# A change to a kernel

A Trainium2 kernel in raw Bass for eight cores. Each change is traced through the code before it is run; then its result is given, and at the end why.

## The inputs

From the reference program:

~~~python
kernel_name = 'mk_decoder_postln_d2_seqx_r8_bf7d46'
~~~

The reference program's inputs, by name, type and shape, before any split over the cores:

~~~text
x: float32 [32, 128, 128]
ctx_1024: float32 [32, 128, 128]
fside_BxSx4_0: float32 [32, 128, 4]
L0_attn_Wq: float32 [128, 128]
L0_attn_bq: float32 [128]
L0_attn_Wk: float32 [32, 128]
L0_attn_bk: float32 [32]
L0_attn_Wv: float32 [32, 128]
L0_attn_bv: float32 [32]
L0_attn_Wo: float32 [128, 128]
L0_attn_bo: float32 [128]
L0_xattn_Wq: float32 [128, 1024]
L0_xattn_Wk: float32 [128, 1024]
L0_xattn_Wv: float32 [128, 1024]
L0_xattn_Wo: float32 [1024, 128]
L0_ffn_switch_w: float32 [128, 8]
L0_ffn_switch_b: float32 [8]
L0_ffn_w1: float32 [8, 128, 512]
L0_ffn_b1: float32 [8, 512]
L0_ffn_w2: float32 [8, 512, 128]
L0_ffn_b2: float32 [8, 128]
L1_attn_w_qkv: float32 [3072, 128]
L1_attn_w_out: float32 [128, 1024]
L1_attn_b_out: float32 [128]
L1_xattn_Wq: float32 [1024, 128]
L1_xattn_bq: float32 [1024]
L1_xattn_Wk: float32 [1024, 128]
L1_xattn_bk: float32 [1024]
L1_xattn_Wv: float32 [1024, 128]
L1_xattn_bv: float32 [1024]
L1_xattn_Wo: float32 [128, 1024]
L1_xattn_bo: float32 [128]
L1_xattn_Wg: float32 [16, 8]
L1_xattn_bg: float32 [16]
L1_ffn_router_w: float32 [128, 8]
L1_ffn_router_b: float32 [8]
L1_ffn_w1: float32 [8, 128, 512]
L1_ffn_b1: float32 [8, 512]
L1_ffn_w2: float32 [8, 512, 128]
L1_ffn_b2: float32 [8, 128]
~~~

## The kernel

This version passes the check below. Parts that the changes do not touch are left out, as marked.

~~~python
from contextlib import ExitStack
import numpy as np
import concourse.bass as bass
from concourse import mybir
F32 = mybir.dt.float32
BF16 = mybir.dt.bfloat16
F32R = mybir.dt.float32r
ALU = mybir.AluOpType
ACT = mybir.ActivationFunctionType
AX = mybir.AxisListType
NCORES = 8
NB = 32 // NCORES
S = 128
D = 128
H = 16
G = 4
HG = H // G
# ... lines 18 to 24 left out
CLIP = 1e-6
# ... lines 26 to 59 left out
class Core:
    def __init__(self, nc, stack, dram):
# ... lines 62 to 66 left out
        self.bank = [stack.enter_context(nc.psum_tensor(f"bank{i}", [128, 512], F32)) for i in range(8)]
# ... lines 68 to 92 left out
        self.shifted_mem = self.sb("shifted_mem", [128, 2, HG * S])
        self.probs_mem = self.sb("probs_mem", [128, G, HG * S])
        self.probsT_mem = self.sb("probsT_mem", [128, HG, S])
# ... lines 96 to 104 left out
    def sb(self, name, shape, dt=F32, stack=None):
        return (stack or self.stack).enter_context(self.nc.sbuf_tensor(name, shape, dt))
# ... lines 107 to 116 left out
def value_weights(core, layer, old_read=()):
    def scalar(act):
        def quarter(k, g):
            if g == 2 * (1 - layer):
# ... lines 121 to 123 left out
                act.activation(core.wv_high[:, :], core.lev_w[2], ACT.Copy).then_inc(core.s_wvh, 1)
# ... lines 125 to 146 left out
class Geometry:
# ... lines 148 to 152 left out
    def __init__(self, core, emb, scratch):
# ... lines 154 to 162 left out
        self.boxes = part(BOXES)
# ... lines 164 to 180 left out
    def load(self, sp):
        sp.dma_start(self.boxes, self.dram["boxes_wide"]).then_inc(self.s_in, 16)
# ... lines 183 to 187 left out
    def pair(self, t, q):
        return t[:, q * self.W:(q + 1) * self.W]
    def by_pairs(self, t, q, r0, r1):
        return self.pair(t, q)[r0:r1].rearrange("p (n m) -> p n m", n=self.NJ)
    def grid(self, t, q, r0, r1):
        return t[r0:r1, q * S:(q + 1) * S].rearrange("p (a n) -> p a n", a=1).broadcast_to([r1 - r0, self.NJ, S])
    def columns(self, t, q, r0, r1):
        return t[r0:r1, q * self.NJ:(q + 1) * self.NJ].rearrange("p (n a) -> p n a", a=1)\
            .broadcast_to([r1 - r0, self.NJ, S])
    def gpsimd(self, pool):
        K, pos = self.K, self.pos
        def prepare():
# ... lines 200 to 204 left out
            pool.tensor_scalar(self.size, self.size, 1.0, 1.0, ALU.mult, ALU.add)
            pool.tensor_scalar(self.size_j, self.size_j, 1.0, 1.0, ALU.mult, ALU.add).then_inc(self.s_pre, 1)
# ... lines 207 to 209 left out
            pool.tensor_scalar(lo[0:K], lo[0:K], 0.5, 0.0, ALU.mult, ALU.add)
            pool.tensor_scalar(lo_j[0:K], lo_j[0:K], 0.5, 0.0, ALU.mult, ALU.add).then_inc(self.s_pre, 1)
        def distance(q):
# ... lines 213 to 218 left out
            pool.tensor_tensor(t, t, self.grid(self.size, q, 0, K), ALU.mult).then_inc(self.s_dist, 1)
        def angle(q, part):
            t, m, off, n = self.pair(pos, q), self.pair(self.turns, q), self.pair(self.off, q), 7 * q
            if part == 0:
                pool.wait_ge(self.s_log, 2)
                pool.wait_ge(self.s_diff, q + 1)
                pool.tensor_scalar(t, t, 100.0, 0.0, ALU.mult, ALU.add).then_inc(self.s_ang, 1)
                pool.wait_ge(self.s_ang, n + 1)
                pool.tensor_scalar(m, t, float(1 / (2 * np.pi)), MAGIC, ALU.mult, ALU.add).then_inc(self.s_ang, 1)
                pool.wait_ge(self.s_ang, n + 2)
                pool.tensor_scalar(m, m, 1.0, -MAGIC, ALU.mult, ALU.add).then_inc(self.s_ang, 1)
            else:
                for step, turn in enumerate((TWO_PI_HI, TWO_PI_LO)):
                    pool.wait_ge(self.s_ang, n + 3 + 2 * step)
                    pool.tensor_scalar(off, m, -turn, 0.0, ALU.mult, ALU.add).then_inc(self.s_ang, 1)
# ... lines 234 to 245 left out
    def vector(self, v):
        K, pos = self.K, self.pos
        def floor(q):
            t = self.pair(pos, q)[0:K]
            v.wait_ge(self.s_dist, 2 * q + 2)
            v.scalar_tensor_tensor(out=t, in0=t, scalar=-1.0, in1=t, op0=ALU.mult, op1=ALU.max)\
# ... lines 252 to 258 left out
        def bound(q):
            t = self.pair(pos, q)
# ... lines 261 to 263 left out
            v.scalar_tensor_tensor(out=self.pair(self.cosines, q), in0=t, scalar=-1.0, in1=t, op0=ALU.mult,
# ... lines 265 to 277 left out
    def scalar(self, act):
        K = self.K
        def logs():
# ... lines 281 to 285 left out
            act.preload_act_table(ACT.Exp)
        def quarter(k, g):
# ... lines 288 to 292 left out
            elif (k, g) == COSINE_AT:
                act.activation(self.cosines, self.cosines, ACT.Sin, bias=self.quarter_turn[:, :], scale=-1.0)\
# ... lines 295 to 297 left out
class Tail:
    def __init__(self, core, st, name, bank, bias=None, router=None, x_ready=None, b0=0, done=0):
        self.core, self.bank, self.bias, self.router, self.x_ready = core, bank, bias, router, x_ready
        self.b0, self.done = b0, done
        self.steps = 3 + (bias is not None)
        sb = lambda n, shape: core.sb(f"{name}{b0}_{n}", shape, stack=st)
# ... lines 304 to 323 left out
    def residual(self, v, b):
# ... lines 325 to 332 left out
        if self.bias is not None:
            v.tensor_tensor(self.res[:, :], self.res[:, :], self.bias, ALU.add).then_inc(self.res_step, 1)
# ... lines 335 to 345 left out
    def normalise(self, v, b):
        v.wait_ge(self.rstd_ready, b + 1)
        v.tensor_scalar(self.tokens(self.core.x_all, b), self.res[:, :], self.mv[:, 0:1], self.rstd[:, 0:1],
                        ALU.subtract, ALU.mult).then_inc(self.xn_ready, 1)
# ... lines 350 to 352 left out
    def move_xT(self, act, b, bank):
        act.wait_ge(self.x_turned, b + 1)
        act.activation(self.tokens(self.core.xT_all, b), bank, ACT.Copy).then_inc(self.x_moved, 1)
# ... lines 356 to 365 left out
        pe.wait_ge(self.x_moved, b + 1)
        pe.wait_ge(self.logits_moved, b + 1)
class Phase:
    def __init__(self, tensor=None, scalar=None, vector=None, gpsimd=None):
        self.tensor, self.scalar, self.vector, self.gpsimd = tensor, scalar, vector, gpsimd
def rope_phase(core, st, scratch):
    dram = core.dram
    HD, VW = 8, 32
    sb = lambda n, shape: core.sb(f"rope_{n}", shape, stack=st)
    sem = lambda n: core.sem(f"rope_{n}")
# ... lines 376 to 382 stand in the diff
    top = sb("top", [128, 2, HG])
    ctx = sb("ctx", [128, 2, H, HD])
    ctxT = sb("ctxT", [128, S])
    first = sb("first", [128, 2 * 192 + 2 * HD])
    wqkv, bqkv = first[:, 0:192], first[:, 192:384]
    cos, sin = first[:, 384:384 + HD], first[:, 384 + HD:384 + 2 * HD]
    out_w = sb("out_w", [128, 2 * D])
    wo, bias = out_w[:, 0:D], out_w[:, D:2 * D]
    z = sb("z", [128, 192])
# ... lines 392 to 395 left out
    raw = sb("raw", [128, HG, S])
# ... lines 397 to 399 left out
    s_prj = [sem("projected0"), sem("projected1")]
    s_mov = [sem("moved0"), sem("moved1")]
# ... lines 402 to 404 left out
    s_scores = sem("scores_ready")
    s_top = sem("top_ready")
    s_exp = sem("exp_ready")
    s_turn = sem("probs_turned")
# ... lines 409 to 417 left out
    tail = Tail(core, st, "rope", bank_t, bias[:, :], None, lambda b: (core.s_x, 16 * X_LOADS))
    core.take_banks(0, bank0=(s_exp, G * NB), bank1=(s_exp, G * NB), bank2=(s_pT, G * NB), bank3=(s_raw, NB),
                    bank4=(s_mov[0], 2 * NB), bank5=(s_mov[1], NB), bank6=(s_cTm, NB), bank7=(tail.x_moved, NB))
# ... lines 421 to 428 left out
    def tensor(pe):
        def project(b, part):
            if part == 0:
                if b > 0:
                    pe.wait_ge(s_mov[0], 2 * b)
                pe.matmul(bank_j[0][:, 0:192], core.xT_all[:, b * S:(b + 1) * S], wqkv[:, :],
                          start=True, stop=True).then_inc(s_prj[0], 1)
            if part == 2:
                pe.wait_ge(s_pad, b + 1)
                if b > 0:
                    pe.wait_ge(s_mov[1], b)
                for r in range(4):
                    mm = pe.transpose(bank_j[1][:, r * S:(r + 1) * S],
                                      qpad[:, 4 * r:4 * r + 4, :].rearrange("p h d -> p (h d)"), core.ident[:, :])
                mm.then_inc(s_prj[1], 1)
# ... lines 444 to 460 stand in the diff
                mm = pe.transpose(bank_p[:, g * S:(g + 1) * S], probs[:, i, g, :], core.ident[:, :])
            mm.then_inc(s_turn, 1)
        def weigh_values(b):
            pe.wait_ge(s_pT, HG * (b + 1))
            if b > 0:
                pe.wait_ge(s_raw, b)
            pe.wait_ge(s_val, b + 1)
            for g in range(G):
                mm = pe.matmul(bank_o[32 * g:32 * g + 32, :], val[:, b % 2, g, :],
                               probsT[:, g, :, :].rearrange("p i n -> p (i n)"), start=True, stop=True)
            mm.then_inc(s_ctx, 1)
        def turn_back(b):
# ... lines 473 to 475 left out
            for i in range(HG):
# ... lines 477 to 490 left out
        def warm(n):
            zero = kT[:, 1, :, :].rearrange("p g n -> p (g n)").bitcast(BF16)
            for _ in range(n):
                pe.matmul(bank_o[:, :], zero[:, 0:128], zero[:, 0:512], start=True, stop=True)
        def quarter(k, g):
            if k == -1:
                if g == 0:
                    pe.wait_ge(s_ones, 1)
                    warm(5)
                    pe.wait_ge(s_w, 16 * FIRST_LOADS)
                    pe.wait_ge(s_ones, 4)
                project(0, g)
                if g in (0, 2):
                    warm(5)
# ... lines 505 to 512 stand in the diff
                turn_context(k - 2)
            if g == 2 and 0 <= k - 1 < NB:
                weigh_values(k - 1)
            if g == 1 and 2 <= k < NB + 2:
                project_out(k - 2)
            if g >= 2 and k < NB:
                turn_probs(k, g - 2)
            elif g < 2 and 0 <= k - 1 < NB:
                turn_probs(k - 1, g + 2)
# ... lines 522 to 526 left out
    def vector(v):
        def rotate(b):
            v.wait_ge(s_prj[0], 2 * b + 1)
            if b > 0:
                v.wait_ge(s_val, b)
            v.tensor_tensor(z[:, :], bank_j[0][:, 0:192], bqkv[:, :], ALU.add).then_inc(s_mov[0], 1)
            v.wait_ge(s_mov[0], 2 * b + 1)
            z3 = z[:, 0:160].rearrange("p (h d) -> p h d", d=HD)
            zc3 = zc[:, :].rearrange("p (h d) -> p h d", d=HD)
            zs3 = zs[:, :].rearrange("p (h d) -> p h d", d=HD)
            def wide(t, a, e):
                return t[:, a:e].rearrange("p (a d) -> p a d", a=1).broadcast_to([128, 20, e - a])
            v.tensor_tensor(zc3, z3, wide(cos, 0, 8), ALU.mult)
            v.tensor_tensor(zs3[:, :, 0:4], z3[:, :, 1:8:2], wide(sin, 0, 4), ALU.mult)
            v.tensor_tensor(zs3[:, :, 4:8], z3[:, :, 0:8:2], wide(sin, 4, 8), ALU.mult).then_inc(s_rope, 1)
            v.wait_ge(s_rope, b + 1)
            def by_group(t3):
                return t3.rearrange("p (g i) d -> p g i d", g=G)
            v.tensor_tensor(qpad[:, :, 0:8].rearrange("p (i g) d -> p g i d", g=G),
                            by_group(zc3[:, 0:16, :]), by_group(zs3[:, 0:16, :]), ALU.add)
            v.tensor_tensor(kpad[:, :, 0:8], zc3[:, 16:20, :], zs3[:, 16:20, :], ALU.add).then_inc(s_pad, 1)
# ... lines 548 to 563 stand in the diff
            i4 = inv_all[:, :].rearrange("p (g i a) -> p g i a", g=G, a=1)
            v.wait_ge(s_back, b + 1)
            v.reciprocal(i4, o4[:, :, :, HD:HD + 1]).then_inc(s_inv, 1)
            v.wait_ge(s_inv, b + 1)
            v.tensor_tensor(ctx[:, b % 2, :, :].rearrange("p (g i) d -> p g i d", g=G),
                            o4[:, :, :, 0:HD], i4.broadcast_to([128, G, HG, HD]), ALU.mult).then_inc(s_norm, 1)
        def quarter(k, g):
# ... lines 571 to 576 stand in the diff
                    v.memset(kpad[:, :, :], 0.0).then_inc(s_ones, 1)
                    v.wait_ge(s_ones, 4)
                    v.wait_ge(s_w, 16 * FIRST_LOADS)
                    v.wait_ge(core.started, 1)
                empty(0, g)
# ... lines 582 to 589 stand in the diff
                tail.normalise(v, k - 2)
            if k + 1 < NB:
                empty(k + 1, g)
            if g == 3 and 0 <= k - 1 < NB:
                scale_context(k - 1)
        return quarter
# ... lines 596 to 606 stand in the diff
        def move_probs(b, i):
            act.wait_ge(s_turn, HG * b + i + 1)
            if b > 0:
                act.wait_ge(s_ctx, b)
            act.activation(probsT[:, :, i, :], bank_p[:, :].rearrange("p (g n) -> p g n", g=G), ACT.Copy)\
                .then_inc(s_pT, 1)
        def exponentials(b, g):
# ... lines 614 to 623 stand in the diff
            act.activation(ctxT[:, :], bank_b[:, 0:S], ACT.Copy).then_inc(s_cTm, 1)
        def move_raw(b):
            act.wait_ge(s_ctx, b + 1)
            if b > 0:
                act.wait_ge(s_back, b)
            act.activation(raw[:, :, :].rearrange("p i n -> p (i n)"), bank_o[:, :], ACT.Copy).then_inc(s_raw, 1)
        def quarter(k, g):
            if k == -1:
                if g == 0:
                    act.wait_ge(core.started, 1)
                    act.preload_act_table(ACT.Exp)
# ... lines 635 to 660 left out
def cross_phase(core, st, layer, x_before, xT_before, router, emb=None, scratch=None,
                fold_after=None, rest_free=None):
    dram = core.dram
    boxes = layer == 1
    w = "x1" if boxes else "x0"
    B0, BEND = NB * layer, NB * (layer + 1)
    HD, CH, VW, FILLS = 64, 8, 65, 3
    sb = lambda n, shape, dt=F32: core.sb(f"cross{layer}_{n}", shape, dt, stack=st)
    sem = lambda n: core.sem(f"cross_{n}")
    bank_s, bank_p, bank_t = core.bank[0:2], core.bank[2], core.bank[6]
    bank_o = core.bank[7 if boxes else 3]
    bank_g = [core.bank[5], core.bank[3]]
    qT = core.qT_mem[:, :, 0:CH * S].rearrange("p a (c n) -> p a c n", c=CH)
    kT = core.kT_mem[:, :, 0:CH * S].rearrange("p a (c n) -> p a c n", c=CH)
    val = core.val_mem[:, :, 0:H * VW].rearrange("p a (h d) -> p a h d", h=H)
    shifted = core.shifted_mem[:, :, :].rearrange("p a (h n) -> p a h n", h=HG)
    probs = core.probs_mem[:, :, :].rearrange("p g (h n) -> p g h n", h=HG)
# ... lines 678 to 681 left out
    top = sb("top", [128, 2, HG])
    inv = sb("inv", [128, HG])
# ... lines 684 to 686 left out
    s_prj = [sem("projected0"), sem("projected1")]
    s_mov = [sem("moved0"), sem("moved1")]
    s_scores = sem("scores_ready")
    s_top = sem("top_ready")
    s_shift = sem("shifted")
    s_exp = sem("exp_ready")
    s_turn = sem("probs_turned")
# ... lines 694 to 700 left out
    bias = None
    if boxes:
        KB = 96
        bias = sb("out_bias", [128, D])
# ... lines 705 to 721 left out
        wl += [(bq[:, :], dram["x1_bq"]), (bk[:, :], dram["x1_bk"]), (bv[:, :], dram["x1_bv"]),
               (bias[:, :], broadcast_rows(dram["x1_bo"], 128)),
               (wbox[:, :, :].rearrange("p h j -> p (h j)"), dram["x1_wbox_sel"]),
               (bg_rest[:, :], broadcast_rows(dram["x1_bg"], KB))]
    tail = Tail(core, st, "cross", bank_t, bias[:, :] if boxes else None, (rw[:, :], rb[:, :]), x_before, B0,
                3 * B0)
    before = core.take_banks(
        1 + 3 * layer, bank0=(s_shift, G * BEND), bank1=(s_shift, G * BEND), bank2=(s_pT, G * BEND),
        bank4=(s_mov[1 if boxes else 0], FILLS * BEND), bank6=(tail.logits_moved, BEND),
        **(dict(bank7=(s_norm, G * BEND), bank5=(s_gated, G * NB), bank3=(s_gated, G * NB)) if boxes
           else dict(bank3=(s_norm, G * BEND), bank5=(s_mov[1], FILLS * BEND))))
    def bank_j(b, k):
        return core.bank[5 if k == 1 and (not boxes or b == B0) else 4]
    def head(g, i):
        return 8 * (g // 2) + 2 * i + g % 2
# ... lines 737 to 739 left out
    def load_weights(sp):
        if layer > 0:
            for k in range(2):
                sp.wait_ge(s_prj[k], FILLS * B0)
            sp.wait_ge(tail.out_ready, B0)
        for t, n in zip(core.att_w, "qk" if boxes else "qkv"):
# ... lines 746 to 752 left out
    def load_feats(sp, b):
        par = b % 2
        if b >= 2:
            sp.wait_ge(s_box, 2 * (b - 1))
        for trig in range(2):
            for kind in range(2):
                p, r = 64 * trig + 32 * kind, 64 * kind + 32 * par
                sp.dma_start(feats[p:p + 32, par, :, :].rearrange("p a n -> p (a n)"),
                             emb[b // 2, trig, r:r + 32, :]).then_inc(s_feats[par], 16)
    def tensor(pe):
        def fill(k, b, n):
            if boxes and b > B0 and k == 1:
                pe.wait_ge(s_mov[0], FILLS * b + n + 1)
            elif boxes and b > B0 and (b, n) != (B0 + 1, 0):
                pe.wait_ge(s_mov[1], FILLS * b + n)
            elif b > 0 or n > 0:
                pe.wait_ge(s_mov[k], FILLS * b + n)
        def project(b, part, banks):
# ... lines 771 to 775 left out
            for k in banks:
                fill(k, b, part)
                if part < 2:
                    wt = (wq, wk)[part]
                    source = (core.xT_all, core.cT_all)[part][:, c0:c0 + S]
                    for cc in range(4):
                        c = 4 * k + cc
                        mm = pe.matmul(bank_j(b, k)[:, cc * S:(cc + 1) * S], wt[:, c * 128:(c + 1) * 128], source,
                                       start=True, stop=True)
                elif boxes:
                    pe.wait_ge(s_cl, 1)
                    pe.wait_ge(core.s_wvl, 2)
                    mm = three_products(pe, bank_j(b, k)[:, :], [t[:, c0:c0 + S] for t in c_parts],
                                        [t[:, k * 512:(k + 1) * 512] for t in (core.wv_high, core.wv_low)])
                else:
                    mm = pe.matmul(bank_j(b, k)[:, :], core.cT_all[:, c0:c0 + S], wv[:, k * 512:(k + 1) * 512],
                                   start=True, stop=True)
                mm.then_inc(s_prj[k], 1)
        def scores(b, g):
            t, par = G * b + g, b % 2
# ... lines 796 to 808 stand in the diff
                pe.wait_ge(s_feats[par], 64 * (lb // 2 + 1))
                if lb == 0:
                    pe.wait_ge(s_mov[1], FILLS * (b + 1))
            if lb > 0 or g > 0:
                pe.wait_ge(s_gated, G * lb + g)
            h0 = 8 * (g // 2)
            for X in range(2):
                pe.matmul(bank_g[X][:, :], ones[:, :], bg_wide[:, h0:h0 + 8, :].rearrange("p h n -> p (h n)"),
                          start=True, stop=False, skip_group_check=True)
                for j in range(4):
                    out = bank_g[X][:, :].rearrange("p (h n) -> p h n", h=8)
                    mm = pe.matmul(out[:, :, 16 * j:16 * j + 16], feats[:, par, 4 * X + j, :],
                                   wbox[:, h0:h0 + 8, :], start=False, stop=(j == 3), skip_group_check=True)
            mm.then_inc(s_box, 1)
        def turn_probs(b, g):
            t = G * b + g
            if boxes:
                pe.wait_ge(s_gated, t - G * B0 + 1)
            else:
                pe.wait_ge(s_exp, t + 1)
            if t > 0:
                pe.wait_ge(s_pT, t)
            for i in range(HG):
                mm = pe.transpose(bank_p[:, i * S:(i + 1) * S], probs[:, g, i, :], core.ident[:, :])
            mm.then_inc(s_turn, 1)
        def weigh_values(b, g):
# ... lines 835 to 838 left out
            if g == 0:
                for k in range(2):
                    pe.wait_ge(s_mov[k], FILLS * (b + 1))
            for i in range(HG):
                mm = pe.matmul(bank_o[:, i * VW:(i + 1) * VW], probsT[:, i, :], val[:, b % 2, head(g, i), :],
# ... lines 844 to 876 left out
        def quarter(k, g):
            b = B0 + k
            now, last, older = 0 <= k < NB, 0 <= k - 1 < NB, k >= 2
# ... lines 880 to 885 left out
            if k == -1:
                if g == 0:
                    pe.wait_ge(s_w, 16 * len(wl))
                    pe.wait_ge(core.s_ctx, 16)
                    pe.wait_ge(core.att_loaded, 112 if boxes else 64)
                    if boxes:
# ... lines 892 to 895 left out
            if k == NB + 1:
                if g == 0:
                    turn_context(b - 2, 1)
                elif g == 1:
                    project_out(b - 2)
                elif g == 2:
                    turn_x(b - 2)
                else:
                    tail.route(pe, b - 2)
# ... lines 905 to 913 stand in the diff
            if k + 1 < NB and boxes and g > 0:
                project(b + 1, g - 1, (1,))
            if g == 0 and older and now:
                project_out(b - 2)
            if g == 3 and now:
                weigh_values(b, 0)
            elif g < 3 and last:
                weigh_values(b - 1, g + 1)
            if g == 3 and older:
                tail.route(pe, b - 2)
            if g >= 2 and now:
# ... lines 925 to 927 left out
            if g == 0 and older and not now:
                project_out(b - 2)
            if k + 1 < NB:
                project(b + 1, g, (0,) if boxes else (0, 1))
# ... lines 932 to 940 left out
    def vector(v):
        def empty(b, part):
            if part == 3:
                return
            par = b % 2
            v.wait_ge(s_prj[1], FILLS * b + part + 1)
            if part == 2:
                v.tensor_copy(val[:, par, 8:16, 0:HD], bank_j(b, 1)[:, :].rearrange("p (h d) -> p h d", d=HD))\
                    .then_inc(s_mov[1], 1)
                return
            dst = (qT, kT)[part][:, par, 4:8, :]
            if boxes:
                bb = (bq, bk)[part][:, 4:8].rearrange("p (c a) -> p c a", a=1).broadcast_to([128, 4, S])
                v.tensor_tensor(dst, bank_j(b, 1)[:, :].rearrange("p (c n) -> p c n", c=4), bb, ALU.add)\
                    .then_inc(s_mov[1], 1)
            else:
                v.tensor_copy(dst.rearrange("p c n -> p (c n)"), bank_j(b, 1)[:, :]).then_inc(s_mov[1], 1)
        def gate(b, g):
            lb = b - B0
            v.wait_ge(s_exp, G * b + g + 1)
            if g % 2 == 0:
                v.wait_ge(s_box, 2 * lb + g // 2 + 1)
            for X in range(2):
                p = probs[:, g, :, 64 * X:64 * X + 64]
                box = bank_g[X][:, :].rearrange("p (h n) -> p h n", h=8)[:, g % 2:8:2, :]
                ins = v.scalar_tensor_tensor(out=p, in0=box, scalar=CLIP, in1=p, op0=ALU.max, op1=ALU.mult)
            ins.then_inc(s_gated, 1)
        def shift(b, g):
            t = G * b + g
            sc = bank_s[g % 2][:, :].rearrange("p (h n) -> p h n", h=HG)
            v.wait_ge(s_scores, t + 1)
            v.tensor_reduce(top[:, g % 2, :], sc, AX.X, ALU.max).then_inc(s_top, 1)
            v.wait_ge(s_top, t + 1)
            if t >= 2:
                v.wait_ge(s_exp, t - 1)
            v.tensor_tensor(shifted[:, g % 2, :, :], sc, top[:, g % 2, :].rearrange("p (h a) -> p h a", a=1)
                            .broadcast_to([128, HG, S]), ALU.subtract).then_inc(s_shift, 1)
        def scale_context(b, g):
            t = G * b + g
            o3 = bank_o[:, 0:HG * VW].rearrange("p (h d) -> p h d", d=VW)
            v.wait_ge(s_ctx, t + 1)
            v.reciprocal(inv[:, :].rearrange("p (h a) -> p h a", a=1), o3[:, :, HD:VW]).then_inc(s_inv, 1)
            v.wait_ge(s_inv, t + 1)
            h0 = head(g, 0)
            v.tensor_tensor(ctx[:, b % 2, h0:h0 + 7:2, :], o3[:, :, 0:HD],
                            inv[:, :].rearrange("p (h a) -> p h a", a=1).broadcast_to([128, HG, HD]), ALU.mult)\
                .then_inc(s_norm, 1)
        def split_box_bias():
# ... lines 989 to 1001 left out
            for part in range(3):
                r = 32 * part
                v.tensor_copy(bg_wide[r:r + 1, :, :], bg_part[r:r + 1, part, :].rearrange("p (h n) -> p h n", n=1)
                              .broadcast_to([1, H, 64])).then_inc(s_bg, 1)
        def quarter(k, g):
            b = B0 + k
            now, last, older = 0 <= k < NB, 0 <= k - 1 < NB, k >= 2
# ... lines 1009 to 1012 left out
            if k == -2:
                if g == 1:
                    v.tensor_copy(bv_wide[:, :, :], bv[:, :].rearrange("p (c a) -> p c a", a=1)
                                  .broadcast_to([128, CH, 128])).then_inc(s_bias, 1)
                elif g == 3:
                    v.wait_ge(s_bias, 2)
                    v.tensor_tensor(bias[:, :], bias[:, :], bank_t[:, 3 * D:4 * D], ALU.add).then_inc(s_bias, 1)
                return
            if k <= 0 and g == 0:
                v.memset(val[:, (b + 1) % 2, :, HD:VW], 1.0)
            if k == -1:
                if g == 0:
                    v.wait_ge(s_w, 16 * len(wl))
                if not boxes:
# ... lines 1027 to 1036 left out
            if now:
# ... lines 1038 to 1040 left out
            if k + 1 < NB and boxes and g > 0:
# ... lines 1042 to 1046 left out
            if g == 3 and now:
# ... lines 1048 to 1050 left out
            if boxes and now:
                gate(b, g)
            if k + 1 < NB and not boxes:
                empty(b + 1, g)
        return quarter
    def scalar(act):
        def empty(b, part, k=0):
            if part == 3:
                return
            par = b % 2
            act.wait_ge(s_prj[k], FILLS * b + part + 1)
            if part == 2:
                act.activation(val[:, par, 8 * k:8 * k + 8, 0:HD],
                               bank_j(b, k)[:, :].rearrange("p (h d) -> p h d", d=HD), ACT.Copy)\
                    .then_inc(s_mov[k], 1)
                return
            dst = (qT, kT)[part]
            if not boxes:
                act.activation(dst[:, par, 0:4, :].rearrange("p c n -> p (c n)"), bank_j(b, k)[:, :], ACT.Copy)\
                    .then_inc(s_mov[k], 1)
                return
            for c in range(4):
                ins = act.activation(dst[:, par, 4 * k + c, :], bank_j(b, k)[:, c * S:(c + 1) * S], ACT.Identity,
                                     bias=(bq, bk)[part][:, 4 * k + c:4 * k + c + 1])
            ins.then_inc(s_mov[k], 1)
        def move_probs(b, g):
            act.wait_ge(s_turn, G * b + g + 1)
            if G * b + g > 0:
                act.wait_ge(s_ctx, G * b + g)
            act.activation(probsT[:, :, :].rearrange("p h n -> p (h n)"), bank_p[:, :], ACT.Copy)\
                .then_inc(s_pT, 1)
        def exponentials(b, g):
            t = G * b + g
            act.wait_ge(s_shift, t + 1)
            if t >= G:
                act.wait_ge(s_turn, t - 3)
            act.activation(probs[:, g, :, :].rearrange("p h n -> p (h n)"),
                           shifted[:, g % 2, :, :].rearrange("p h n -> p (h n)"), ACT.Exp,
                           scale=float(HD) ** -0.5).then_inc(s_exp, 1)
        def move_context(b, half):
# ... lines 1091 to 1093 left out
            act.activation(ctxT[:, 4 * half:4 * half + 4, :].rearrange("p c n -> p (c n)"), bank_t[:, :],
                           ACT.Copy).then_inc(s_cTm, 1)
        def quarter(k, g):
            b = B0 + k
            now, last, older = 0 <= k < NB, 0 <= k - 1 < NB, k >= 2
            if k <= -2:
                if (k, g) == (-3, 2):
                    act.wait_ge(*rest_free)
                    act.activation(c_parts[0][:, :], core.cT_all[:, :], ACT.Copy).then_inc(s_ch, 1)
                return
            if k == -1:
# ... lines 1105 to 1107 left out
                if boxes:
# ... lines 1109 to 1116 left out
            if now and boxes:
                exponentials(b, g)
            if g >= 2 and now:
# ... lines 1120 to 1122 left out
            if now and not boxes:
# ... lines 1124 to 1145 left out
    phase.projected = [(s, FILLS * BEND) for s in s_prj]
    return phase
class Experts:
# ... lines 1149 to 1151 left out
        sb, sem = core.sb, lambda n: core.sem("experts_" + n)
# ... lines 1153 to 1205 left out
    def load_w1(self, sp, layer, pair):
        n = E // 2 * layer + pair
        if n >= 2:
            sp.wait_ge(self.s_w1l, n - 1)
        sp.dma_start(self.w1[:, n % 2, :].rearrange("p (e f) -> p e f", e=2),
                     self.core.dram[f"f{layer}_w1"][2 * pair:2 * pair + 2].rearrange("e p f -> p e f"))\
# ... lines 1212 to 1219 left out
    def split(self, layer):
        def scalar(act):
            def quarter(k, g):
                n = E // 2 * layer + k
                if g == 1:
# ... lines 1225 to 1227 left out
                    act.activation(self.w1h[:, k, :], self.w1[:, n % 2, :], ACT.Copy).then_inc(self.s_w1h, 1)
# ... lines 1229 to 1238 left out
    def layer(self, layer, tail, tail_batches):
# ... lines 1240 to 1244 left out
        before = core.take_banks(2 + 3 * layer, bank0=(self.s_a, FC * STEPS * (layer + 1)),
                                 bank1=(self.s_a, FC * STEPS * (layer + 1)),
                                 **{f"bank{n}": (self.s_acc, STEPS * (layer + 1)) for n in at_y})
# ... lines 1248 to 1259 left out
        def tensor(pe):
            def hidden(tile, e, i):
# ... lines 1262 to 1265 left out
                for half in range(2):
                    if i > 0:
                        pe.wait_ge(self.s_a, FC * (i - 1) + 2 * half + 2)
                    for c in (2 * half, 2 * half + 1):
                        cs = slice((e % 2) * F + c * 128, (e % 2) * F + (c + 1) * 128)
# ... lines 1271 to 1300 left out
        def scalar(act):
            def high(tile):
                act.wait_ge(tail.x_moved, tail_batches + HB * (tile % HALVES + 1))
                act.activation(self.xh[:, tile % 2, :], tokens(core.xT_all, tile), ACT.Copy).then_inc(self.s_xh, 1)
            def exponentials(tile):
                act.wait_ge(self.s_gate, gate_steps(tile) + self.GATE_EXP[layer])
                if top2:
                    act.activation(self.m_e[:, :], self.m_d[:, :], ACT.Exp).then_inc(self.s_gexp, 1)
                else:
                    act.activation(self.t_b[:, :, :], self.t_c[:, :, :], ACT.Exp).then_inc(self.s_gexp, 1)
            def quarter(k, g):
# ... lines 1312 to 1324 left out
                for c in range(FC):
                    act.wait_ge(self.s_h, 2 * i + c // 2 + 1)
                    act.activation(self.hid[:, i % 2, c, :], hidden_chunk(c), func,
                                   bias=self.b1[:, layer, e, c:c + 1]).then_inc(self.s_a, 1)
                if e == E - 1 and not top2:
                    act.preload_act_table(ACT.Exp)
            return quarter
        def vector(v):
# ... lines 1333 to 1336 left out
            def choose(tile, part):
# ... lines 1338 to 1345 left out
                rank = self.order[:, :].rearrange("p (a e) -> p a e", a=1).broadcast_to([128, HB, E])
                def step(ins):
                    nonlocal n
                    n += 1
                    ins.then_inc(self.s_gate, 1)
                def did(ins):
                    step(ins)
                    v.wait_ge(self.s_gate, n)
                def wide(t):
                    return t[:, :].rearrange("p (b a) -> p b a", a=1).broadcast_to([128, HB, E])
                def first_of_largest(source, top, pick):
                    did(v.tensor_tensor(pick, source, wide(top), ALU.is_equal))
                    did(v.tensor_tensor(t_a[:, :, :], pick, rank, ALU.mult))
                    did(v.tensor_reduce(m_b[:, :], t_a[:, :, :], AX.X, ALU.max))
                    did(v.tensor_tensor(pick, t_a[:, :, :], wide(m_b), ALU.is_equal))
                if part == 0:
# ... lines 1362 to 1366 left out
                    if top2:
                        did(v.scalar_tensor_tensor(out=t_b[:, :, :], in0=gates, scalar=NEG, in1=lg, op0=ALU.mult,
# ... lines 1369 to 1371 left out
                elif not top2:
# ... lines 1373 to 1375 left out
                    did(v.tensor_tensor(gates, gates, wide(m_c), ALU.mult))
                else:
# ... lines 1378 to 1381 left out
                    step(v.tensor_tensor(gates, gates, wide(m_a), ALU.mult))
                    did(v.tensor_tensor(m_b[:, :], m_e[:, :], m_a[:, :], ALU.mult))
                    did(v.tensor_tensor(t_c[:, :, :], t_c[:, :, :], wide(m_b), ALU.mult))
                    did(v.tensor_tensor(gates, gates, t_c[:, :, :], ALU.add))
            def add_bias(tile, e):
# ... lines 1387 to 1390 left out
                for t in range(HB):
                    at = self.acc[:, tile % 2, t, :]
                    from_ = tokens(core.x_all, tile)[:, t * D:(t + 1) * D] if e == 0 else at
                    ins = v.scalar_tensor_tensor(out=at, in0=self.b2[:, e * D:(e + 1) * D],
                                                 scalar=self.gates[:, tile % 2, t, e:e + 1], in1=from_,
                                                 op0=ALU.mult, op1=ALU.add)
                ins.then_inc(self.s_bias, 1)
            def add_expert(i):
# ... lines 1399 to 1402 left out
                for t in range(HB):
                    at = self.acc[:, tile % 2, t, :]
                    ins = v.scalar_tensor_tensor(out=at, in0=y_half(i)[:, t * D:(t + 1) * D],
                                                 scalar=self.gates[:, tile % 2, t, e:e + 1], in1=at,
                                                 op0=ALU.mult, op1=ALU.add)
                ins.then_inc(self.s_acc, 1)
            def normalise(tile):
                v.wait_ge(self.s_acc, E * (tile + 1))
                for t in range(HB):
                    ins = v.bn_stats(self.stats[:, t, :], self.acc[:, tile % 2, t, :])
                ins.then_inc(self.s_norm, 1)
                core.wait_apart(v, self.s_norm, 2 * tile + 1)
                for t in range(HB):
                    ins = v.bn_aggr(self.mv[:, t, :], self.stats[:, t, :])
                ins.then_inc(self.s_norm, 1)
                v.wait_ge(self.s_rs, tile + 1)
                for t in range(HB):
                    ins = v.tensor_scalar(tokens(core.x_all, tile)[:, t * D:(t + 1) * D],
                                          self.acc[:, tile % 2, t, :], self.mv[:, t, 0:1], self.rstd[:, t:t + 1],
                                          ALU.subtract, ALU.mult)
                ins.then_inc(self.s_xn, 1)
# ... lines 1424 to 1465 left out
def levels_phase(core, st, x_before):
    dram = core.dram
    HD, CH = 64, 8
    PAIRS, COARSE = 48, 64
    WIDE = COARSE + S
    VW = HD + 4
    FILLS = 3
    sb = lambda n, shape, dt=F32: core.sb(f"levels_{n}", shape, dt, stack=st)
    sem = lambda n: core.sem(f"levels_{n}")
    bank_s, bank_j, bank_x = core.bank[2:4], core.bank[4:6], core.bank[6]
    bank_o, bank_t = core.bank[0:2], core.bank[7]
    qT = core.qT_mem[:, :, 0:CH * WIDE].rearrange("p a (c n) -> p a c n", c=CH)
    kT = core.kT_mem[:, :, 0:CH * WIDE].rearrange("p a (c n) -> p a c n", c=CH)
    val = core.val_mem[:, :, :].rearrange("p a (h d) -> p a h d", h=H)
    shifted = core.shifted_mem[:, :, :].rearrange("p a (h n) -> p a h n", h=16)
    probs = core.probs_mem[:, 0:2, :].rearrange("p a (h n) -> p a h n", h=16)
# ... lines 1482 to 1484 left out
    bias = sb("bias", [128, D])
# ... lines 1486 to 1491 left out
    top = sb("top", [128, 2, 16])
# ... lines 1493 to 1495 left out
    sums = sb("sums", [128, 2 * HG, 5])
    inv = sb("inv", [128, 2 * HG])
# ... lines 1498 to 1504 left out
    s_prj = [sem("projected0"), sem("projected1")]
    s_mov = [sem("moved0"), sem("moved1")]
    s_scores = sem("scores_ready")
    s_sh = sem("shift_step")
    s_shift = sem("shifted")
    s_exp = sem("exp_ready")
# ... lines 1511 to 1519 left out
    wl = [(bias[:, :], broadcast_rows(dram["a1_bo"], 128)),
# ... lines 1521 to 1523 left out
    tail = Tail(core, st, "levels", bank_t, bias[:, :], None, x_before)
    SETS = 7
    COARSE_STEPS = 5
    before = core.take_banks(3, bank0=(s_norm, G * NB), bank1=(s_norm, G * NB), bank2=(s_shift, 2 * NB),
                             bank3=(s_shift, 2 * NB), bank4=(s_mov[0], FILLS * NB), bank5=(s_mov[1], FILLS * NB),
                             bank6=(tail.x_moved, NB), bank7=(tail.res_step, tail.before(NB)))
    def heads(g):
        return [8 * (g % 2) + 2 * i + g // 2 for i in range(HG)]
# ... lines 1532 to 1539 left out
    def bank_to_store(copy, par, f):
        bank = bank_j[f % 2]
        h0 = 4 * (f % 2)
        if f < 4:
            return copy((qT, kT)[f // 2][:, par, h0:h0 + 4, COARSE:WIDE], bank[:, :].rearrange("p (c n) -> p c n", c=4))
        return copy(val[:, par, 2 * h0:2 * h0 + 8, 0:HD], bank[:, :].rearrange("p (h d) -> p h d", d=HD))
    def tensor(pe):
# ... lines 1547 to 1561 left out
        def scores(b, X):
            r, par = 64 * X, b % 2
            for j in range(2):
                pe.wait_ge(s_mov[j], FILLS * b + 2)
            if b > 0:
                pe.wait_ge(s_sh, 2 * (2 * (b - 1) + X) + 1)
            for c in range(CH):
                for j in range(4):
                    p = 32 * j
                    pe.matmul(bank_s[X][p:p + 32, 32 * c:32 * c + 32], qT[r:r + 64, par, c, COARSE + p:COARSE + p + 32],
                              kT[r:r + 64, par, c, COARSE + p:COARSE + p + 32], start=True, stop=True)
        def coarse_scores(b, X):
            r, par = 64 * X, b % 2
            pe.wait_ge(s_pool, COARSE_STEPS * (b + 1))
            for c in range(CH):
                q, k = qT[r:r + 64, par, c, :], kT[r:r + 64, par, c, :]
                for j in range(3):
                    p = 32 * j
                    out = bank_s[X][p:p + 32, 256 + 32 * c:288 + 32 * c].rearrange("p (a n) -> p a n", a=2)
# ... lines 1581 to 1583 left out
            mm.then_inc(s_scores, 1)
        def project(b, *fills):
            par = b % 2
            if 0 in fills:
                pe.wait_ge(s_xe, b + 1)
            for f in fills:
                k = f % 2
                if b > 0 or f >= 2:
                    pe.wait_ge(s_mov[k], FILLS * b + f // 2)
                if f < 4:
                    w = wq if f < 2 else wk
                    for cc in range(4):
                        c = 4 * k + cc
                        mm = pe.matmul(bank_j[k][:, cc * S:(cc + 1) * S], w[:, c * 128:(c + 1) * 128],
                                       xT_in[:, par, :], start=True, stop=True)
                else:
                    pe.wait_ge(s_xl, b + 1)
                    pe.wait_ge(core.s_wvl, 1)
                    mm = three_products(pe, bank_j[k][:, :], [t[:, :] for t in x_parts],
                                        [t[:, k * 512:(k + 1) * 512] for t in (core.wv_high, core.wv_low)])
                mm.then_inc(s_prj[k], 1)
        def weigh_values(b, g):
            X = g // 2
            pe.wait_ge(s_near, 2 * b + X + 1)
            pe.wait_ge(s_placed, 2 * b + X + 1)
            if g % 2 == 0:
                for j in range(2):
                    pe.wait_ge(s_mov[j], FILLS * (b + 1))
# ... lines 1612 to 1633 left out
        def quarter(k, g):
# ... lines 1635 to 1656 left out
            if g == 0:
                if k == 0:
                    claim(pe, before, 2, 3)
                    pe.wait_ge(s_set, SETS)
                    scores(0, 0)
# ... lines 1662 to 1674 left out
            elif g == 1:
                if k == 0:
                    scores(0, 1)
# ... lines 1678 to 1688 left out
            elif g == 2:
# ... lines 1690 to 1695 left out
                if k > 0 and more:
                    scores(k + 1, 0)
            else:
                if k == 0:
                    claim(pe, before, 0, 1)
                    weigh_values(0, 0)
                    scores(1, 0)
# ... lines 1703 to 1711 left out
                if more:
                    scores(k + 1, 1)
# ... lines 1714 to 1718 left out
    def scalar(act):
        def move_in(b):
            act.wait_ge(s_in, b + 1)
            act.activation(xT_in[:, b % 2, :], bank_x[:, (b % 2) * S:(b % 2 + 1) * S], ACT.Copy).then_inc(s_xe, 1)
        def high(b):
            act.wait_ge(s_xe, b + 1)
            if b > 0:
                for k in range(2):
                    act.wait_ge(s_prj[k], FILLS * b)
            act.activation(x_parts[0][:, :], xT_in[:, b % 2, :], ACT.Copy).then_inc(s_xh, 1)
        def exponentials(b, X):
            act.wait_ge(s_shift, 2 * b + X + 1)
            act.activation(probs[:, X, :, :].rearrange("p h n -> p (h n)"),
                           shifted[:, X, :, :].rearrange("p h n -> p (h n)"), ACT.Exp,
                           scale=float(HD) ** -0.5).then_inc(s_exp, 1)
        def empty(b, *fills):
            if b >= NB:
                return
            for f in fills:
                act.wait_ge(s_prj[f % 2], FILLS * b + f // 2 + 1)
                bank_to_store(lambda o, i: act.activation(o, i, ACT.Copy), b % 2, f).then_inc(s_mov[f % 2], 1)
        def move_context(b, half):
            act.wait_ge(s_cT, 2 * b + half + 1)
            act.activation(ctxT[:, 4 * half:4 * half + 4, :].rearrange("p c n -> p (c n)"), bank_t[:, :], ACT.Copy)\
# ... lines 1743 to 1795 left out
    def vector(v):
# ... lines 1797 to 1800 left out
        def shift(b, X):
            n = 2 * b + X
            sc = shifted[:, X, :, :].rearrange("p (l h) n -> p l h n", l=2)
            v.wait_ge(s_scores, n + 1)
            scores = bank_s[X][:, :].rearrange("p (l h n) -> p l h n", l=2, h=8)
            for level, scale in enumerate((1.0, level_scale[:, 0:1])):
                ins = v.scalar_tensor_tensor(
                    out=sc[:, level], in0=scores[:, level], scalar=scale,
                    in1=mask[:, level:level + 1, :].broadcast_to([128, 8, 32]), op0=ALU.mult, op1=ALU.add)
            ins.then_inc(s_sh, 1)
            v.wait_ge(s_sh, 2 * n + 1)
            v.tensor_reduce(top[:, X, :], shifted[:, X, :, :], AX.X, ALU.max).then_inc(s_sh, 1)
            v.wait_ge(s_sh, 2 * n + 2)
            v.tensor_tensor(shifted[:, X, :, :], shifted[:, X, :, :],
                            top[:, X, :].rearrange("p (h a) -> p h a", a=1).broadcast_to([128, 16, 32]),
                            ALU.subtract).then_inc(s_shift, 1)
        def spread(b, X):
            n = 2 * b + X
            v.wait_ge(s_exp, n + 1)
            near = probs[0:96, X, 8:16, 0:16].rearrange("p h (m a) -> p h m a", a=1)
            v.tensor_copy(fine[0:96, X, :, :].rearrange("p h (m a) -> p h m a", a=2),
                          near.broadcast_to([96, 8, 16, 2])).then_inc(s_fine, 1)
            for j in range(4):
                p = 32 * j
                v.transpose(probsT[p:p + 32, X, :, p:p + 32], probs[p:p + 32, X, 0:8, :])
            v.wait_ge(s_fine, 2 * n + 1)
            far = probs[0:96, X, 8:16, 16:24].rearrange("p h (m a) -> p h m a", a=1)
            f4 = fine[0:96, X, :, :].rearrange("p h (m a) -> p h m a", a=4)
            v.tensor_tensor(f4, f4, far.broadcast_to([96, 8, 8, 4]), ALU.add).then_inc(s_fine, 1)
# ... lines 1830 to 1833 left out
        def scale_context(b, X):
            n = 2 * b + X
            o3 = [bank_o[a][:, 0:HG * VW].rearrange("p (h d) -> p h d", d=VW) for a in range(2)]
            for a in range(2):
                v.wait_ge(s_ctx, G * b + 2 * X + a + 1)
                v.tensor_tensor(sums[:, a * HG:(a + 1) * HG, 0:4], o3[a][:, :, HD:VW],
                                level_w[:, :].rearrange("p (a q) -> p a q", a=1).broadcast_to([128, HG, 4]),
                                ALU.mult).then_inc(s_sum, 1)
# ... lines 1842 to 1846 left out
            for a in range(2):
                h0 = heads(2 * X + a)[0]
                v.tensor_tensor(ctx[:, b % 2, h0:h0 + 7:2, :], o3[a][:, :, 0:HD],
                                inv[:, a * HG:(a + 1) * HG].rearrange("p (h a) -> p h a", a=1)
                                .broadcast_to([128, HG, HD]), ALU.mult).then_inc(s_norm, 1)
        def quarter(k, g):
            if k == -1:
                if g == 2:
# ... lines 1855 to 1857 left out
                    for X in range(2):
                        v.memset(bank_s[X][96:128, 256:512], 0.0).then_inc(s_set, 1)
                    for par in range(2):
                        v.tensor_copy(val[:, par, :, HD:VW], quad[:, :].rearrange("p (a q) -> p a q", a=1)
                                      .broadcast_to([128, H, 4])).then_inc(s_set, 1)
# ... lines 1863 to 1897 left out
    def gpsimd(pool):
        def coarse(b, k):
# ... lines 1900 to 1902 left out
            for j in range(2):
                pool.wait_ge(s_mov[j], FILLS * b + k + 1)
# ... lines 1905 to 2117 left out
~~~

## The check

Each version is built for the chip and then run in the instruction-level simulator with its race detector on. The run must end, and the outputs must be finite and agree with the reference within bounds. A version can fail by a data race, a semaphore race, a deadlock, NaN or inf, wrong values, a read of memory that it has not written, or a refusal by the build. The simulator fills memory that was never written with NaN and refuses most reads of bytes that still belong to an earlier tile.

## Change 1, to the kernel above

~~~diff
--- before.py
+++ after.py
@@ -376,7 +376,8 @@
     bank_s, bank_p, bank_o, bank_j = core.bank[0:2], core.bank[2], core.bank[3], core.bank[4:6]
     bank_b, bank_t = core.bank[6], core.bank[7]
     qT = sb("qT", [128, 2, 4, S])
-    kT = sb("kT", [128, 2, G, S])
+    kT = sb("kT", [128, 2, 2, S])
+    own = sb("own", [128, 2])
     val = sb("val", [128, 2, 4, VW])
     probs = sb("probs", [128, G, HG, S])
     probsT = scratch.rearrange("p (g i n) -> p g i n", g=G, i=HG)
@@ -444,17 +445,22 @@
                 pe.wait_ge(s_mov[0], 2 * b + 1)
                 pe.transpose(bank_j[0][:, 0:S], kpad[:, :, :].rearrange("p h d -> p (h d)"),
                              core.ident[:, :]).then_inc(s_prj[0], 1)
-        def scores(b, i):
-            t, par = HG * b + i, b % 2
+        def scores(b, pair):
+            t, par = G * b + 2 * pair, b % 2
             pe.wait_ge(s_mov[0], 2 * (b + 1))
             pe.wait_ge(s_mov[1], b + 1)
             if t >= 2:
-                pe.wait_ge(s_exp, t - 1)
-            pe.matmul(bank_s[i % 2][:, :], qT[:, par, i, :], kT[:, par, :, :].rearrange("p g n -> p (g n)"),
-                      start=True, stop=True).then_inc(s_scores, 1)
+                pe.wait_ge(s_exp, t)
+            for i in range(2):
+                for r in range(2):
+                    mm = pe.matmul(bank_s[r][:, 2 * i * S:2 * (i + 1) * S], qT[64 * r:64 * r + 64, par, 2 * pair + i, :],
+                                   kT[64 * r:64 * r + 64, par, :, :].rearrange("p g n -> p (g n)"),
+                                   start=True, stop=True)
+                    if i == 1:
+                        mm.then_inc(s_scores, 1)
         def turn_probs(b, i):
             t = HG * b + i
-            pe.wait_ge(s_exp, t + 1)
+            pe.wait_ge(s_exp, G * b + 2 * (i // 2) + 2)
             if t > 0:
                 pe.wait_ge(s_pT, t)
             for g in range(G):
@@ -505,8 +511,8 @@
                 return
             if k == 0 and g == 0:
                 pe.wait_ge(core.s_x, 16 * X_LOADS)
-            if k < NB:
-                scores(k, g)
+            if k < NB and g % 2 == 0:
+                scores(k, g // 2)
             if g == 0 and k >= 3:
                 turn_x(k - 3)
             if g == 0 and 2 <= k < NB + 2:
@@ -548,16 +554,21 @@
         def empty(b, part):
             if part == 0:
                 rotate(b)
-            if part == 2:
+            if part == 3:
                 v.wait_ge(s_prj[1], b + 1)
                 v.tensor_copy(val[:, b % 2, :, 0:HD], z[:, 160:192].rearrange("p (h d) -> p h d", d=HD))\
                     .then_inc(s_val, 1)
+                v.wait_ge(s_prj[0], 2 * b + 2)
+                if b >= 2:
+                    v.wait_ge(s_scores, G * (b - 1))
+                v.tensor_tensor(kT[:, b % 2, :, :],
+                                bank_j[0][:, 0:S].rearrange("p (a n) -> p a n", a=1).broadcast_to([128, 2, S]),
+                                own[:, :].rearrange("p (g a) -> p g a", a=1).broadcast_to([128, 2, S]), ALU.mult)\
+                    .then_inc(s_mov[0], 1)
         def largest(b, g):
             t = G * b + g
             sc = bank_s[g % 2][:, :].rearrange("p (h n) -> p h n", h=HG)
             v.wait_ge(s_scores, t + 1)
-            if t >= 2:
-                v.wait_ge(s_exp, t - 1)
             v.tensor_reduce(top[:, g % 2, :], sc, AX.X, ALU.max, negate=True).then_inc(s_top, 1)
         def scale_context(b):
             o4 = bank_b[:, :].rearrange("p (i g d) -> p g i d", i=HG, g=G)
@@ -571,6 +582,9 @@
             if k == -1:
                 if g == 0:
                     v.memset(kT[:, :, :, :], 0.0).then_inc(s_ones, 1)
+                    for g in range(G):
+                        v.memset(own[32 * g:32 * g + 32, g % 2:g % 2 + 1], 1.0)
+                        v.memset(own[32 * g:32 * g + 32, 1 - g % 2:2 - g % 2], 0.0)
                     v.memset(val[:, :, :, HD + 1:VW], 0.0)
                     v.memset(val[:, :, :, HD:HD + 1], 1.0).then_inc(s_ones, 1)
                     v.memset(qpad[:, :, :], 0.0).then_inc(s_ones, 1)
@@ -582,8 +596,9 @@
                 return
             if (k, g) == (NB - 1, 3):
                 tail.normalise(v, k - 2)
-            if k < NB:
+            if k < NB and g % 2 == 0:
                 largest(k, g)
+                largest(k, g + 1)
             if g == 2 and 2 <= k < NB + 2:
                 tail.residual(v, k - 2)
             if g == 3 and 2 <= k < NB + 2 and k != NB - 1:
@@ -596,11 +611,6 @@
     def scalar(act):
         def empty(b, part):
             if part == 2:
-                act.wait_ge(s_prj[0], 2 * b + 2)
-                for g in range(G):
-                    r = slice(32 * g, 32 * g + 32)
-                    ins = act.activation(kT[r, b % 2, g, :], bank_j[0][r, 0:S], ACT.Copy)
-                ins.then_inc(s_mov[0], 1)
                 act.wait_ge(s_prj[1], b + 1)
                 act.activation(qT[:, b % 2, :, :].rearrange("p c n -> p (c n)"), bank_j[1][:, :], ACT.Copy,
                                scale=float(HD) ** -0.5).then_inc(s_mov[1], 1)
@@ -614,10 +624,12 @@
             t = G * b + g
             act.wait_ge(s_top, t + 1)
             if t >= G:
-                act.wait_ge(s_turn, t - 3)
-            for h in range(HG):
-                ins = act.activation(probs[:, g, h, :], bank_s[g % 2][:, h * S:(h + 1) * S], ACT.Exp,
-                                     bias=top[:, g % 2, h:h + 1])
+                act.wait_ge(s_turn, G * (b - 1) + 2 * (g // 2) + 2)
+            for i in range(2):
+                for at in range(2):
+                    n = 2 * i + at
+                    ins = act.activation(probs[:, 2 * (g // 2) + i, 2 * (g % 2) + at, :],
+                                         bank_s[g % 2][:, n * S:(n + 1) * S], ACT.Exp, bias=top[:, g % 2, n:n + 1])
             ins.then_inc(s_exp, 1)
         def move_context(b):
             act.wait_ge(s_cT, b + 1)
@@ -796,13 +808,15 @@
             for k in range(2):
                 pe.wait_ge(s_mov[k], FILLS * (b + 1) - 1)
             if t >= 2:
-                pe.wait_ge(s_shift, t - 1)
+                pe.wait_ge(s_shift, t)
             for i in range(HG):
-                h = head(g, i)
-                c, r = h // 2, HD * (h % 2)
-                mm = pe.matmul(bank_s[g % 2][:, i * S:(i + 1) * S], qT[r:r + HD, par, c, :],
-                               kT[r:r + HD, par, c, :], start=True, stop=True)
-            mm.then_inc(s_scores, 1)
+                for odd in range(2):
+                    h = head(g + odd, i)
+                    c, r = h // 2, HD * (h % 2)
+                    mm = pe.matmul(bank_s[odd][:, i * S:(i + 1) * S], qT[r:r + HD, par, c, :],
+                                   kT[r:r + HD, par, c, :], start=True, stop=True)
+                    if i == HG - 1:
+                        mm.then_inc(s_scores, 1)
         def box_weights(b, g):
             par, lb = b % 2, b - B0
             if g == 0:
@@ -905,9 +919,9 @@
                 return
             if k == 0:
                 claim(pe, before, *((0, 1), (), (2,), (7 if boxes else 3,))[g])
-            if now:
+            if now and g % 2 == 0:
                 scores(b, g)
-                if boxes and g % 2 == 0:
+                if boxes:
                     if k == 0 and g == 0:
                         claim(pe, before, 5, 3)
                     box_weights(b, g)
~~~

### Trace

1. The hunks, in order.
 - Rope buffers: `kT` goes from `[128, 2, G, S]` to `[128, 2, 2, S]`; a new `own` is `[128, 2]`.
 - Rope PE `scores(b, pair)`: four matmuls on 64-row halves into `bank_s[0]` and `bank_s[1]`, two increments of `s_scores`, wait on `s_exp` at t. `turn_probs` waits for a whole pair.
 - Rope PE `quarter`: `scores` only on even g.
 - Rope vector `empty`: the `val` copy moves from part 2 to part 3, and a masked `kT` write with a `s_mov[0]` increment joins it. `largest` loses its `s_exp` wait.
 - Rope vector `quarter`, k == -1: eight memsets of `own` inside `for g in range(G):`. Later, two `largest` calls per even g.
 - Rope scalar: the `kT` copy leaves; `exponentials` has new indices and a new `s_turn` wait.
 - Cross PE: `scores` issues a pair, called on even g.

2. Rope layout. `kpad` transposed puts group g on rows 32g to 32g+31. `own[32g.., g % 2]` is 1 and the other column 0. So on rows 64r to 64r+63, `kT[..., a, :]` keeps group 2r+a and zeroes the other. `qT[..., i, :]` holds `qpad` block i, with groups on the same rows. Then `bank_s[r][:, (2i+a)*S ...]` holds head (2*pair+i, group 2r+a). `exponentials` reads column n = 2i+at of `bank_s[g % 2]` and writes `probs[:, 2*(g // 2)+i, 2*(g % 2)+at, :]`. `turn_probs` reads `probs[:, i, g, :]`, so the indices agree.

3. Operand rules. Each matmul has K = 64, M = 128 and N = 256. The two row tiles, r = 0 and r = 1, write different banks; the Trainium skill's PSUM page warns only against different row tiles in one bank. Within a bank, i = 0 and i = 1 use disjoint columns, each with `start=True, stop=True`, and nothing accumulates, so the cleared bits cost nothing. The `kT` multiply takes one PSUM input and one SBUF input, which VectorE allows. `warm` views `kT[:, 1]` as 256 fp32, or 512 bf16 columns, exactly covering `zero[:, 0:512]`.

4. Does dropping the `s_exp` wait from `largest` expose `top`? For t = 4b+2p or the next, `largest` waits `s_scores` at t+1. The matmul that raises it follows `pe.wait_ge(s_exp, t)` with t = 4b+2p, so exponentials up to that t minus 1 have read `top` and both banks. At the first pair t = 0 there is no earlier reader; at t = 2 the wait is 2; for b = 1 it is 4. The chain through PE covers it.

5. Removed scalar block: its waits were `s_prj[0]` at 2b+2 and it raised `s_mov[0]` to 2b+2. The vector version carries the same wait, raises the same semaphore, and adds `s_scores` at G*(b-1) for b >= 2, which covers batches 0 to b-2, the last reader of that parity. Bank 4's total of 2*NB stays.

6. Now the vector's k == -1 quarter. Its function is `def quarter(k, g):`, and inside `if g == 0:` the new text is `for g in range(G):`, followed by memsets that use g. Does the loop variable outlive the loop, and is g used afterwards? Python rebinds the parameter; with G = 4 it leaves g = 3. After the block come `v.wait_ge(s_ones, 4)`, `v.wait_ge(s_w, ...)`, `v.wait_ge(core.started, 1)`, and then, one level out but still under `k == -1`, `empty(0, g)`.

7. The call for (k, g) = (-1, 0) therefore traces `empty(0, 3)`, not `empty(0, 0)`. `rotate(b)` is called only for `part == 0`. The remaining k == -1 calls carry g = 1, 2, 3, giving `empty(0, 1)`, `empty(0, 2)` and `empty(0, 3)`. None is part 0. From k = 0 on, `empty(k + 1, g)` handles batches 1 and up. So `rotate(0)` is never emitted.

8. What the vector then does first: `v.wait_ge(s_prj[1], b + 1)`, that is 1. `s_prj[1]` is raised only by `project(b, 2)`, after `pe.wait_ge(s_pad, b + 1)`, also 1. `s_pad` is raised only in `rotate`. Nothing precedes the vector's wait that raises it.

9. PE does not even get that far. `project(0, 0)` runs, raising `s_prj[0]` to 1. `project(0, 1)` stops at `pe.wait_ge(s_mov[0], 2 * b + 1)`, value 1. `s_mov[0]` is raised in `rotate`, right after the `z` add, and in the part-3 `kT` write; the first is missing and the second lies behind the vector's `s_prj[1]` wait. PE waits on vector at `s_mov[0]`, vector waits on PE at `s_prj[1]`. ACT's part 2 also waits for `s_prj[1]` at 1.

10. Could something else raise these? `s_prj[1]`, `s_mov[0]` and `s_pad` are created for the rope phase under its own names. The cross phase uses other names with its own prefix. Other users could only sit in left-out lines, but the printed protocol, 2 increments of `s_mov[0]` per batch against waits 2b+1 and 2(b+1), leaves no room for an extra one.

11. Does anything fail before the stall? The `own` memsets start at partitions 0, 32, 64 and 96, and their column slices `g % 2` and `1 - g % 2` stay within 2. Inside the loop g is correct, so `own` is filled right. The four `s_ones` increments still total 4, so that wait opens. `warm(5)` follows `s_ones` at 1 and reads a zeroed `kT`. The early window shows no race and no unwritten read in printed lines.

12. Remaining places. With a correct g, the schedule would turn: `exponentials(b, 2)` needs `turn_probs(b-1, 3)`, which PE issues in quarter (b, 1); `turn_probs(b, 0)` at (b, 2) needs exponentials (b, 0) and (b, 1). In the cross phase, `head(g + odd, i)` with g even gives 8*(g // 2)+2i+odd, so r = 64*odd and row tiles go to separate banks; `s_shift` at t covers both banks' earlier reads. ACT's rope `quarter` is left out, so its order is not checked further.

13. Weighing. The shadowed `g` acts while the program is traced, so the missing `rotate(0)` is certain on every schedule, and the stall comes in the prologue of the first attention phase, before any score is computed. No printed line breaks the cycle between `s_mov[0]` and `s_prj[1]`. The forecast is a deadlock with vector, PE and ACT waiting on each other.

Verdict before the run: it deadlocks (chance of passing: 2 in 100).

### Result

The version deadlocked.

~~~text
DeadlockException: Deadlock detected!
simulate(): machine quiescent with 44 timeline(s) still parked — deadlock:
  core 0 I-175: parked on SemWait { wait: SyncWait { sync_type: semaphore, id: 161, ant_name: Some("rope_padded"), wait_mode: sem_ge_imm, wait_value: Some(1), wait_reg: None }, receive_overhead_ns: 29 }
  core 0 I-3271: parked on SemWait { wait: SyncWait { sync_type: semaphore, id: 157, ant_name: Some("rope_projected1"), wait_mode: sem_ge_imm, wait_value: Some(1), wait_reg: None }, receive_overhead_ns: 8 }
[cut]
~~~

## Trying a fix

Steps 6 to 8 found it. I-175 is PE's s_pad wait at 1 in project(0, 2); PE stops there, not at s_mov[0] as step 9 says, because that wait follows it. I-3271, s_prj[1] at 1, is vector's or ACT's. The own loop needs another variable.

~~~diff
--- before.py
+++ after.py
@@ -583,7 +583,7 @@
                 if g == 0:
                     v.memset(kT[:, :, :, :], 0.0).then_inc(s_ones, 1)
-                    for g in range(G):
-                        v.memset(own[32 * g:32 * g + 32, g % 2:g % 2 + 1], 1.0)
-                        v.memset(own[32 * g:32 * g + 32, 1 - g % 2:2 - g % 2], 0.0)
+                    for j in range(G):
+                        v.memset(own[32 * j:32 * j + 32, j % 2:j % 2 + 1], 1.0)
+                        v.memset(own[32 * j:32 * j + 32, 1 - j % 2:2 - j % 2], 0.0)
                     v.memset(val[:, :, :, HD + 1:VW], 0.0)
                     v.memset(val[:, :, :, HD:HD + 1], 1.0).then_inc(s_ones, 1)
~~~

The parameter g stays 0, so empty(0, 0) emits rotate(0), which raises s_mov[0] and s_pad; PE then raises s_prj[1] and s_prj[0] for the part-3 copies. The patch adds no wait or storage. A fault hidden behind the prologue could still show, chiefly in ACT's left-out quarter order, but the printed counts for scores, exponentials, kT reuse and cross banks agree. Chance of passing: 90 in 100.

The patched version passed the check.

The run confirms that the renamed variable cures the fault; the patched version was not run on a chip. It adds no wait and gives up no part of the change: `own` is filled with the same values, and the parameter keeps its 0 for `empty(0, g)`. The forecast left ACT's unprinted quarter order open; the pass answers that for the simulator only. No other printed place needs the same mend.

## Why change 1 failed

The rule that decides the case comes from the code and is ordinary Python: a `for` loop inside a function rebinds a parameter of the same name, and the parameter keeps the loop's last value. Before the change, nothing printed between `if g == 0:` and `empty(0, g)` assigned `g`, and that protected the call.

A chip would hang too (not run). `rotate(0)` is absent from the program, and `rotate(1)`, the next to raise `s_pad`, stands behind the vector's own wait on `s_prj[1]`.

The trace in hindsight. The forecast of a deadlock was right. Steps 6 and 7 decided it.

Step 9 is false in "`project(0, 1)` stops at `pe.wait_ge(s_mov[0], 2 * b + 1)`". That wait stands under `if part == 2:`, after `mm.then_inc(s_prj[1], 1)`, so `project(0, 1)` emits nothing. Its "PE does not even get that far" and "PE waits on vector at `s_mov[0]`" are false for the same reason.

Step 13's "cycle between `s_mov[0]` and `s_prj[1]`" should name `s_pad` and `s_prj[1]`. Step 8 had that pair right. Step 13's "vector, PE and ACT waiting on each other" is false as to ACT: ACT's part 2 waits for PE's `s_prj[1]`, but neither wait of the cycle is for an increment by ACT.

The pass of the patched version settles step 12's open ACT order for the simulator only; that step rested on a left-out ACT `quarter`. The trace named no second fault.

To carry over. When a change adds a Python loop inside a function that builds a kernel, check whether its loop variable reuses a parameter or another local name that later lines still read, and re-trace those lines with the loop's last value.
